# A change to a kernel

A Trainium2 kernel in raw Bass. Each change is traced through the code before it is run; then its result is given, and at the end why.

## The inputs

The reference program's inputs, by name, type and shape:

~~~text
L0_attn_u: float32 [8, 512, 512]
L0_attn_in_proj_w: float32 [2368, 512]
L0_attn_conv_w: float32 [1280, 4]
L0_attn_conv_b: float32 [1280]
L0_attn_dt_bias: float32 [64]
L0_attn_A_log: float32 [64]
L0_attn_D: float32 [64]
L0_attn_norm_weight: float32 [1024]
L0_attn_out_proj_w: float32 [512, 1024]
L0_ffn_gate_up_packed: int32 [2816, 64]
L0_ffn_gate_up_scales: float16 [4, 2816]
L0_ffn_down_packed: int32 [512, 176]
L0_ffn_down_scales: float16 [11, 512]
~~~

## The kernel

This version passes the check below. Parts that the changes do not touch are left out, as marked.

~~~python
from contextlib import ExitStack
import numpy as np
import concourse.bass as bass
from concourse import mybir
ALU = mybir.AluOpType
ACT = mybir.ActivationFunctionType
AX = mybir.AxisListType
F32 = mybir.dt.float32
F16 = mybir.dt.float16
BF16 = mybir.dt.bfloat16
I32 = mybir.dt.int32
U16 = mybir.dt.uint16
RMAX = bass.bass_isa.ReduceOp.max
P = 128
NB = 8
L = 512
DM = 512
KT = DM // P
DI = 1024
CT = DI // P
NH = 64
HD = DI // NH
NS = 128
NP = NH // 2
CH = 64
NC = L // CH
NG = 4
LH = L // 2
SLOTS = NC * NG
TT = L // P
TAPS = 4
IN_COLS = NH + 2 * NS + 2 * DI
FI = 1408
# ... lines 34 to 40 stand in the diff
SPLIT_SLOT = {k + 1: (k,) for k in range(KT)}
DEC = 352
NEG = -1.0e30
LOG1P = [2.0 / (2 * k + 1) for k in range(8)]
HEAD = ["a0", "z1", "z2", "e0", "a1", "e1", "z3", "a2", "a3", "e2", "z4", "z5", "z6", "z7"]
TAIL = {"pro": ["x7", "z0"] + HEAD, "body": ["x7", "z0", "o3", "q3"] + HEAD, "last": ["o3", "q3"]}
# ... lines 47 to 51 left out
CONV_TILES = ["B", "C"] + [f"x{i}" for i in range(CT)]
# ... lines 53 to 55 left out
def need(eng, sem, value):
    if isinstance(value, int) and value <= 0:
        return
    eng.wait_ge(sem, value)
def banks_of(uses):
    return [i % 2 for i in range(len(uses))]
class Stage:
    def __init__(self, kind, b):
        self.kind = kind
        self.scan = b if kind != "pro" else None
        self.proj = {"pro": 0, "body": b + 1, "last": None}[kind]
        uses = {"pro": PRO_USES, "body": BODY_USES, "last": LAST_USES}
        uses = {k: u + [(SLOTS, name) for name in TAIL[k] if name[0] not in "ae" and name != "q3"] for k, u in uses.items()}
        self.uses, self.tail = uses[kind], TAIL[kind]
        pro, body = [[banks_of(uses[k]).count(i) for i in range(2)] for k in ("pro", "body")]
        self.base = [0, 0] if kind == "pro" else [b * body[i] + pro[i] for i in range(2)]
    def bank(self, name):
        at = [u for _, u in self.uses].index(name)
        banks = banks_of(self.uses)
        count = self.base[banks[at]] + banks[:at].count(banks[at])
        return banks[at], count, count + 1
    def at(self, slot):
        return [u for s, u in self.uses if s == slot]
    def before(self):
        return Stage("pro", 0) if isinstance(self.scan, int) and self.scan == 0 else Stage("body", self.scan - 1)
    def last_z(self):
        found = [self.bank(f"z{i}") for i in (CT - 2, CT - 1)]
        assert found[0][0] != found[1][0]
        return [(bk, full) for bk, _, full in found]
class Chain:
    def __init__(self, eng, sem, per, b):
        self.eng, self.sem, self.per, self.base, self.k = eng, sem, per, b * per, 0
    def step(self, ins, then=None):
        self.k += 1
        ins.then_inc(self.sem, 1)
        self.eng.wait_ge(self.sem, self.base + self.k)
        if then:
            then(self.eng)
    def end(self):
        assert self.k == self.per, (self.k, self.per)
def build(nc, u_t, u_tok, w_in_t, conv_w, conv_b, dt_bias, a_log, d_skip, norm_w, w_out_t,
          gu_words, gu_scales, dn_words, dn_scales, all_scales, c_sel, c_rhs, c_lhs, c_dec, c_ident, c_mask,
          c_shift, out, nb=NB):
    ctx = ExitStack()
    with ctx:
        def sem(name):
            return ctx.enter_context(nc.semaphore(name))
        cs_dram = nc.dram_tensor("cs_dram", [nb, 3 * NH, L], BF16, kind="Internal")
        ld_dram = nc.dram_tensor("ld_dram", [nb, 3, NP, 2, L], BF16, kind="Internal")
        x1_dram = nc.dram_tensor("x1_dram", [nb * L, DM], F32, kind="Internal")
        gu_dram = nc.dram_tensor("gu_dram", [2, KT, P, 2 * FI], F16, kind="Internal")
        dn_dram = nc.dram_tensor("dn_dram", [2, P, FT, DM], F16, kind="Internal")
# ... lines 108 to 114 left out
        ident = keep("ident", [P, P])
        half = keep("half", [P, 1])
        w_in_scale, w_in_undo = scal[:, 0:1], scal[:, 1:2]
        gu_in_scale, dn_in_scale = scal[:, 2:3], scal[:, 3:4]
        gate_undo, up_undo, down_undo = scal[:, 4:5], scal[:, 5:6], scal[:, 6:7]
        scratch1 = scal[:, 7:8]
        p1 = ExitStack()
        def sb(name, shape, dt=F32):
# ... lines 123 to 136 stand in the diff
        decay = sb("decay", [P, NG, CT, CH])
        mix = sb("mix", [P, NG, CT, CH])
        xpad = sb("xpad", [P, 2, NP, 2 * HD])
        xend = sb("xend", [P, NP, 2 * HD])
        state = sb("state", [P, DI])
# ... lines 142 to 145 left out
        yoff = sb("yoff", [P, CT, CH])
        y = sb("y", [P, 2, CT, CH])
        sq = sb("sq", [P, CT, CH])
# ... lines 149 to 162 stand in the diff
        cw = sb("cw", [P, 2 + CT, TAPS])
        cws = sb("cws", [P, 2 + CT, TAPS])
        cb = sb("cb", [P, 2 + CT])
        dskip = sb("dskip", [P, CT])
        normw = sb("normw", [P, CT])
        dtbias = sb("dtbias", [NH, 1])
        aneg = sb("aneg", [P, 1])
# ... lines 170 to 174 left out
        utmp = sb("utmp", [P, 2])
        msv = sb("msv", [P, TT])
        rinv = sb("rinv", [P, TT])
# ... lines 178 to 184 stand in the diff
        fw_scale = sb("fw_scale", [P, 2, DEC], F16)
        fw_mag = sb("fw_mag", [P, DEC], I32)
        fw_sign = sb("fw_sign", [P, DEC], I32)
        fw_w = sb("fw_w", [P, DEC])
# ... lines 189 to 196 stand in the diff
        gu_hi = sb2("gu_hi", [P, KT, 2 * FI], F16)
        gu_lo = sb2("gu_lo", [P, KT, 2 * FI], F16)
        dn_hi = sb2("dn_hi", [P, FT, DM], F16)
        dn_lo = sb2("dn_lo", [P, FT, DM], F16)
        xa = sb2("xa", [P, TT, DM])
        xt_hi = sb2("xt_hi", [P, KT, L], F16)
        xt_lo = sb2("xt_lo", [P, KT, L], F16)
# ... lines 204 to 216 left out
        p2.close()
        def bank(name):
            return ctx.enter_context(nc.psum_tensor(name, [P, 512], F32))
# ... lines 220 to 228 stand in the diff
        csp_in = sem("csp_in")
        parts_out = sem("parts_out")
        x1_out = [sem("x1_out0"), sem("x1_out1")]
        fw_in = [sem("fw_in0"), sem("fw_in1")]
        fw_out = [sem("fw_out0"), sem("fw_out1")]
        fw_chain = sem("fw_chain")
        fw_done = sem("fw_done")
        pro_dve = sem("pro_dve")
        pro_act = sem("pro_act")
        pro_pool = sem("pro_pool")
        u_max = sem("u_max")
# ... lines 240 to 243 left out
        in_full = [sem("in_full0"), sem("in_full1")]
        q3_full = sem("q3_full")
        q3_free = sem("q3_free")
        in_free = [sem("in_free0"), sem("in_free1")]
        tap3 = sem("tap3")
        conv_chain = sem("conv_chain")
        silu_done = sem("silu_done")
        dt_act = sem("dt_act")
        dt_dve = sem("dt_dve")
        t_full = sem("t_full")
        t_free = sem("t_free")
        d_full = sem("d_full")
        e_done = sem("e_done")
# ... lines 257 to 261 left out
        s_add = sem("s_add")
# ... lines 263 to 266 left out
        y_done = sem("y_done")
# ... lines 268 to 274 left out
        gw_in = sem("gw_in")
        xa_in = sem("xa_in")
        xr_in = [sem("xr_in0"), sem("xr_in1")]
        tr_full = sem("tr_full")
        xh_done = sem("xh_done")
        xl_done = sem("xl_done")
        g_full = sem("g_full")
        up_full = sem("up_full")
# ... lines 283 to 288 left out
        ms_done = sem("ms_done")
        ri_done = sem("ri_done")
        o_chain = sem("o_chain")
# ... lines 292 to 305 stand in the diff
        @block.sync
        def _(sp):
# ... lines 308 to 317 left out
            def store_parts(b):
                sp.wait_ge(dt_dve, (b + 1) * DT_STEPS)
                settled(sp)
                for half_ in range(2):
                    t, row = slice(half_ * LH, (half_ + 1) * LH), half_ * NH
                    sp.dma_start(cs_dram[b].rearrange("(r q) t -> q r t", r=3)[:, :, t], cs_parts[row:row + NH, :, :])\
                      .then_inc(parts_out, 16)
# ... lines 325 to 351 left out
            def load_fw(b, k):
                kind, i = fw_units[k]
# ... lines 354 to 356 left out
                if kind == "g":
                    cols = bass.ds(b * SLICE_G, DEC)
                    loads = (words, gu_words[:, cols]), (scales, gu_scales[:, cols])
                else:
                    cols = bass.ds(b * SLICE_D + i * (SLICE_D // 2), SLICE_D // 2)
                    loads = [(dst.rearrange("p (g n) -> p g n", g=FT), src[:, :, cols])
                             for dst, src in ((words, dn_words), (scales, dn_scales))]
                for dst, src in loads:
                    sp.dma_start(dst, src).then_inc(fw_in[k % 2], 16)
            def store_fw(b, k):
                kind, i = fw_units[k]
                sp.wait_ge(fw_done, b * 6 + k + 1)
                settled(sp)
                for part, w in enumerate((fw_hi, fw_lo)):
                    if kind == "g":
                        sp.dma_start(gu_dram[part, i][:, bass.ds(b * SLICE_G, DEC)], w[:, k % 2, :]).then_inc(fw_out[k % 2], 16)
                    else:
                        cols = bass.ds(b * SLICE_D + i * (SLICE_D // 2), SLICE_D // 2)
                        sp.dma_start(dn_dram[part][:, :, cols], w[:, k % 2, :].rearrange("p (g n) -> p g n", g=FT)).then_inc(fw_out[k % 2], 16)
# ... lines 376 to 378 left out
                store_fw(b, k)
            def load_head(b):
# ... lines 381 to 386 stand in the diff
                load_res(b, 1)
                load_fw(b, 0)
                load_fw(b, 1)
                for n in range(SLOTS):
# ... lines 391 to 396 stand in the diff
                        store_parts(b + 1)
                    if n == 30 and st.proj is not None:
                        load_head(b + 1)
                    for k, part in DECODE_AT[st.kind].get(n, []):
                        if part == 3:
                            next_fw(b, k)
                    for tt in range(2):
                        if f"o{tt}" in st.at(n):
                            store_x1(b, tt)
                            load_res(b, tt + 2)
                    if "o2" in st.at(n):
                        store_x1(b, 2)
# ... lines 409 to 428 stand in the diff
            load_head(0)
            body(Stage("body", 0))
            with sp.Fori(1, nb - 1) as i:
# ... lines 432 to 448 stand in the diff
                sp.dma_start(xr[:, tt % 2, :], x1_dram[bass.ds(f * L + tt * P, P), :]).then_inc(xr_in[tt % 2], 16)
            def ffn(f, last):
# ... lines 451 to 454 left out
                for tt in range(TT):
                    sp.wait_ge(o_done, f * TT + tt + 1)
                    settled(sp)
                    sp.dma_start(out[bass.ds(f * L + tt * P, P), :], xr[:, tt % 2, :]).then_inc(out_out[tt % 2], 16)
# ... lines 459 to 464 left out
            for k in range(2):
                sp.wait_ge(out_out[k], nb * 32)
        @block.tensor
        def _(pe):
            mm, tr = nc.tensor.matmul, nc.tensor.transpose
            def project(st, name):
                bk, free, _ = st.bank(name)
# ... lines 472 to 477 stand in the diff
                for k in range(KT):
                    for j, (w, u) in enumerate(passes):
                        last = mm(ps_in[bk][0:m, :], w[:, k, col:col + m], u[:, k, :],
                                  start=(k == 0 and j == 0), stop=(k == KT - 1 and j == 2))
                last.then_inc(in_full[bk], 1)
            def square_sum(st, tt):
                pe.wait_ge(sum_chain, (st.scan * NC + 2 * tt + 2) * 3)
                if tt == TT - 1:
                    pe.wait_ge(y1_done, (st.scan + 1) * 7)
                    mm(ps_yo[:, 0:1], ssum[:, tt * P:(tt + 1) * P], ones[:, :], start=True, stop=True).then_inc(q3_full, 1)
                    return
                bk, free, _ = st.bank(f"q{tt}")
                need(pe, in_free[bk], free)
                mm(ps_in[bk][:, 0:1], ssum[:, tt * P:(tt + 1) * P], ones[:, :], start=True, stop=True)\
                    .then_inc(in_full[bk], 1)
            def out_proj(st, tt):
                bk, free, _ = st.bank(f"o{tt}")
                pe.wait_ge(gate_done, st.scan * NC + 2 * tt + 2)
# ... lines 496 to 550 left out
            def from_before(b, c):
                pe.wait_ge(s_add, b * 14 + 2 * c)
# ... lines 553 to 557 left out
            def new_state(b, c):
                pe.wait_ge(xe_done, b * SLOTS + NG * c + NG)
                need(pe, s_add, b * 14 + 2 * c)
                need(pe, y1_done, b * 7 + c)
                if c == 0:
                    need(pe, q3_free, b)
                for h2, to in enumerate((ps_s, ps_yo)):
# ... lines 565 to 570 stand in the diff
                    c, g = n // NG, n % NG
                    if n + 3 < SLOTS:
                        exponents(b, n + 3)
                    if c + 1 < NC:
# ... lines 575 to 578 left out
                    within(b, n)
                    if g == 1 and c > 0:
# ... lines 581 to 586 stand in the diff
                    elif name[0] == "e":
# ... lines 588 to 610 stand in the diff
                for m in range(FT):
                    for off, banks, full, used in ((0, ps_g, g_full, sg_done), (FI, ps_u, up_full, hf_done)):
                        need(pe, used, f * FT + m - 1)
                        col = off + m * P
                        for k in range(KT):
                            for j, (w, x) in enumerate(((gu_hi, xt_hi), (gu_hi, xt_lo), (gu_lo, xt_hi))):
# ... lines 617 to 624 stand in the diff
                        if tt == 0:
                            pe.wait_ge(hh_done, f * FT + k + 1)
                            pe.wait_ge(hl_done, f * FT + k + 1)
                        for j, (h, w) in enumerate(((h_hi, dn_hi), (h_hi, dn_lo), (h_lo, dn_hi))):
                            last = mm(ps_n[tt % 2][:, :], h[:, k, t], w[:, k, :],
                                      start=(k == 0 and j == 0), stop=(k == FT - 1 and j == 2))
# ... lines 631 to 641 stand in the diff
            ffn(nb - 1, True)
        @block.scalar
        def _(act):
            ac = nc.scalar.activation
            def split_hi(b, before, tiles):
                act.wait_ge(u_scale, (b + 1) * 5)
                if before is not None:
                    for bk, count in before.last_z():
                        act.wait_ge(in_full[bk], count)
                for k in tiles:
                    ac(u_hi[:, k, :], u32[:, k, :], ACT.Identity, scale=uscale[:, 0:1]).then_inc(u_hi_done, 1)
            def take_dt(st):
                bk, _, full = st.bank("dt")
                act.wait_ge(in_full[bk], full)
# ... lines 656 to 659 left out
                last.then_inc(in_free[bk], 1)
# ... lines 661 to 663 left out
            def ln_dt(b):
                act.wait_ge(dt_dve, b * DT_STEPS + 15)
                ac(dtc[:, :], dta[:, :], ACT.Ln).then_inc(dt_act, 1)
            def take_conv(st, name):
                m = CONV_TILES.index(name)
                bk, _, full = st.bank(name)
                act.wait_ge(in_full[bk], full)
# ... lines 671 to 673 left out
            def silu_all(st):
                b = st.proj
                bk, _, count = st.bank(CONV_TILES[-1])
                act.wait_ge(in_free[bk], count)
                need(act, t_full, b * 32)
                need(act, yo_full, b * 7)
                need(act, xd_done, b * NC)
                ac(bc[:, :, :], pre[:, 0:2, :], ACT.Silu).then_inc(silu_done, 1)
                for h in range(2):
                    ac(xs[:, 4 * h:4 * h + 4, :], pre[:, 2 + 4 * h:6 + 4 * h, :], ACT.Silu).then_inc(silu_done, 1)
# ... lines 684 to 689 stand in the diff
                    act.wait_ge(sq_done, (st.scan + 1) * NC)
                ac(zg[:, int(name[1]), :], ps_in[bk][:, :], ACT.Silu, scale=uundo[:, 0:1]).then_inc(in_free[bk], 1)
            def use_in(st, slot):
                for name in st.at(slot):
# ... lines 694 to 697 left out
            def aux(b, c, at):
                use = AUX_ORDER[at]
                act.wait_ge(t_full, b * 32 + c * 4 + at + 1)
                if use < 2:
# ... lines 702 to 704 left out
                    for h2 in range(2):
                        rows = slice(h2 * CH, (h2 + 1) * CH)
                        src = ps_t[0:CH, :].rearrange("p (q h d) -> p q h d", h=2, d=HD)[:, :, h2, :]
# ... lines 708 to 724 left out
            def exp_group(b, n):
# ... lines 726 to 728 left out
                ac(decay[:, n % NG, :, :].rearrange("p a b -> p (a b)"), ps_d[n % 2][:, :], ACT.Exp).then_inc(e_done, 1)
            def body(st):
                b = st.scan
                for n in range(SLOTS):
# ... lines 733 to 742 left out
                    if st.proj is not None and n == 7:
                        exp_dt(st.proj)
# ... lines 745 to 752 stand in the diff
                    order.remove("z3")
                    order.insert(order.index("z4"), "z3")
                for name in order:
                    if name in CONV_TILES:
                        take_conv(st, name)
                        if st.kind == "body":
                            square(st.scan, NC - 1)
                        silu_all(st)
                    elif name[0] == "a":
                        aux(st.proj, 0, int(name[1]))
                    elif name[0] == "e":
# ... lines 764 to 796 stand in the diff
                        act.wait_ge(g_full, f * FT + m + 1)
                        need(act, hf_done, f * FT + m - 1)
                        ac(sg[:, m % 2, :], ps_g[m % 2][:, :], ACT.Silu, scale=gate_undo).then_inc(sg_done, 1)
                    if m >= 1:
                        act.wait_ge(hf_done, f * FT + m)
# ... lines 802 to 809 stand in the diff
                    ac(junk[:, :], ps_n[tt % 2][:, :], ACT.Square, scale=down_undo,
                       accum_out=ss2[:, tt % 2:tt % 2 + 1]).then_inc(ss_done, 1)
# ... lines 812 to 820 stand in the diff
            ffn(nb - 1, True)
        @block.vector
        def _(dve):
            v = nc.vector
            def measure_u(b):
                dve.wait_ge(u_in, (b + 1) * 16)
                need(dve, u_all, b)
                v.tensor_reduce(umax[:, :], u32[:, :, :], AX.XY, ALU.max, apply_absolute_value=True).then_inc(u_max, 1)
            def scale_u(b, before):
                ch = Chain(dve, u_scale, 5, b)
                dve.wait_ge(u_all, b + 1)
                if before is not None:
                    for bk, count in before.last_z():
                        dve.wait_ge(in_free[bk], count)
# ... lines 835 to 847 left out
            def taps(st, name):
                m = CONV_TILES.index(name)
                bk, _, _ = st.bank(name)
                at = st.proj * 20 + 2 * m
# ... lines 852 to 864 left out
            def dt_second(b, part):
                ch = Chain(dve, dt_dve, DT_STEPS, b)
                ch.k = DT_PART[part]
                if part == 0:
                    dve.wait_ge(dt_act, b * 2 + 1)
                    ch.step(v.tensor_scalar(dtc[:, :], dtb[:, :], 2.0, None, ALU.add))
                    ch.step(v.reciprocal(dtd[:, :], dtc[:, :]))
                elif part == 1:
                    ch.step(v.tensor_tensor(dtb[:, :], dtb[:, :], dtd[:, :], ALU.mult))
                    ch.step(v.tensor_tensor(dtc[:, :], dtb[:, :], dtb[:, :], ALU.mult))
                    ch.step(v.tensor_scalar(dtd[:, :], dtc[:, :], LOG1P[7], LOG1P[6], ALU.mult, ALU.add))
                    ch.step(v.tensor_tensor(dtd[:, :], dtd[:, :], dtc[:, :], ALU.mult))
                elif part == 2:
                    for k in range(5, 0, -1):
                        ch.step(v.scalar_tensor_tensor(dtd[:, :], dtd[:, :], LOG1P[k], dtc[:, :], ALU.add, ALU.mult))
                elif part == 3:
                    ch.step(v.scalar_tensor_tensor(dtd[:, :], dtd[:, :], LOG1P[0], dtb[:, :], ALU.add, ALU.mult))
                    ch.step(v.scalar_tensor_tensor(dtd[:, :], dta[:, :], 0.0, dtd[:, :], ALU.max, ALU.add))
                    ch.step(v.tensor_scalar(dta[:, :], dtd[:, :], 1e-18, None, ALU.max))
                    ch.step(v.tensor_scalar(dtb[:, :], dtd[:, :], aneg[:, 0:1], None, ALU.mult))
                else:
                    ch.step(v.tensor_tensor_scan(dte[:, :], mask[:, :], dtb[:, :], 0.0, ALU.mult, ALU.add))
                    need(dve, parts_out, b * 96)
                    ch.step(v.tensor_copy(cs_parts[:, 0, :], dte[:, :]))
                    ch.step(v.tensor_tensor(dtf[:, :], dte[:, :], cs_parts[:, 0, :], ALU.subtract))
                    ch.step(v.tensor_copy(cs_parts[:, 1, :], dtf[:, :]))
                    v.tensor_tensor(cs_parts[:, 2, :], dtf[:, :], cs_parts[:, 1, :], ALU.subtract)
                assert part == 4 or ch.k == DT_PART[part + 1]
            def dt_third(b):
                ch = Chain(dve, dt_dve, DT_STEPS, b)
                ch.k = 20
                dve.wait_ge(dt_act, b * 2 + 2)
                ch.step(v.tensor_tensor(dtc[:, :], dtc[:, :], dte[:, :], ALU.subtract))
                ch.step(v.tensor_copy(ld_parts[:, 0, :], dtc[:, :]))
                ch.step(v.tensor_tensor(dtf[:, :], dtc[:, :], ld_parts[:, 0, :], ALU.subtract))
                ch.step(v.tensor_copy(ld_parts[:, 1, :], dtf[:, :]))
                ch.step(v.tensor_tensor(ld_parts[:, 2, :], dtf[:, :], ld_parts[:, 1, :], ALU.subtract))
                ch.end()
# ... lines 903 to 963 left out
            def mean_square(st, tt):
                if tt == TT - 1:
                    full, count, free, src = q3_full, st.scan + 1, q3_free, ps_yo
                else:
                    bk, _, count = st.bank(f"q{tt}")
                    full, free, src = in_full[bk], in_free[bk], ps_in[bk]
# ... lines 970 to 972 left out
            def norm_tile(st, tt):
                b = st.scan
                bk, _, full = st.bank(f"o{tt}")
# ... lines 976 to 981 left out
                v.scalar_tensor_tensor(res[:, i, :], ps_in[bk][:, :], rinv[:, tt:tt + 1], res[:, i, :],
                                       ALU.mult, ALU.add).then_inc(in_free[bk], 1)
                dve.wait_ge(in_free[bk], full)
# ... lines 985 to 987 left out
            def norm_tile_end(st, tt):
                b, i = st.scan, tt % 2
                dve.wait_ge(rstd_done, b * TT + tt + 1)
                v.tensor_scalar(res[:, i, :], res[:, i, :], mv[:, i, 0:1], rstd[:, i:i + 1],
                                ALU.subtract, ALU.mult).then_inc(x1_done, 1)
            def use_in(st, slot):
                for name in st.at(slot):
# ... lines 995 to 997 left out
                        mean_square(st, int(name[1]))
                    elif name[0] == "o":
# ... lines 1000 to 1005 stand in the diff
                mixing(b, 1)
                for n in range(SLOTS):
                    c, g = n // NG, n % NG
                    if n == 0 and st.proj is not None:
                        scale_u(st.proj, st.before())
# ... lines 1011 to 1026 left out
                    if st.proj is not None:
                        if n == 6:
                            dt_first(st)
                        if n in DT_SLOT:
                            dt_second(st.proj, DT_SLOT[n])
                        if n == 23:
                            dt_third(st.proj)
                    for k, part in DECODE_AT[st.kind].get(n, []):
                        decode(b, k, part)
# ... lines 1036 to 1041 stand in the diff
                norm_tile_end(st, TT - 1)
# ... lines 1043 to 1056 stand in the diff
            assert ch.k == MAXES_READY
            dve.wait_ge(pro_pool, 2)
            ch.step(v.tensor_scalar(maxes[:, :], maxes_all[:, :], 1e-30, None, ALU.max))
# ... lines 1060 to 1066 left out
            v.tensor_scalar(up_undo, inv2[:, 1:2], 2.0 ** -31, None, ALU.mult)
            ch.step(v.tensor_scalar(scratch1, pow2[:, 1:2], pow2[:, 1:2], 0.5, ALU.mult, ALU.mult))
            assert ch.k == W_SCALED
# ... lines 1070 to 1104 stand in the diff
                    dve.wait_ge(sg_done, f * FT + m + 1)
                    need(dve, hh_done, f * FT + m - 1)
# ... lines 1107 to 1114 stand in the diff
                    dve.wait_ge(ss_done, f * TT + tt + 1)
                    v.tensor_scalar(ms2[:, i:i + 1], ss2[:, i:i + 1], 1.0 / DM, 1e-6, ALU.mult, ALU.add).then_inc(ms_done, 1)
                    dve.wait_ge(ri_done, f * TT + tt + 1)
                    ch.step(v.tensor_scalar(rk2[:, i:i + 1], ri2[:, i:i + 1], down_undo, None, ALU.mult))
                    dve.wait_ge(xr_in[i], f * 32 + 16 * (tt // 2) + 16)
                    ch.step(v.scalar_tensor_tensor(xr[:, i, :], ps_n[i][:, :], rk2[:, i:i + 1], xr[:, i, :],
                                                   ALU.mult, ALU.add))
                    ch.step(v.bn_stats(bn2[:, i, :], xr[:, i, :]), settled)
                    ch.step(v.bn_aggr(mv2[:, i, :], bn2[:, i, :]))
                    v.tensor_scalar(mv2[:, i, 1:2], mv2[:, i, 1:2], 1e-5, None, ALU.add).then_inc(o_chain, 1)
                    dve.wait_ge(rs_done, f * TT + tt + 1)
                    v.tensor_scalar(xr[:, i, :], xr[:, i, :], mv2[:, i, 0:1], rs2[:, i:i + 1],
                                    ALU.subtract, ALU.mult).then_inc(o_done, 1)
# ... lines 1128 to 1136 stand in the diff
            ffn(nb - 1, True)
        @block.gpsimd
        def _(pool):
            g_ = nc.gpsimd
            def reduce_u(b):
                pool.wait_ge(u_max, b + 1)
# ... lines 1143 to 1145 left out
            def to_end(b, n):
                c, g = n // NG, n % NG
                pool.wait_ge(e_done, b * SLOTS + n + 1)
                pool.wait_ge(t_free, b * 32 + c * 4 + 3)
# ... lines 1150 to 1268 left out
    zs, xb, ds = w_in[:DI], w_in[DI:2 * DI + 2 * NS], w_in[2 * DI + 2 * NS:]
# ... lines 1270 to 1272 left out
    sel = np.zeros((2, NH, CT, P), np.float32)
# ... lines 1274 to 1287 left out
    mask = np.broadcast_to(np.arange(LH) % CH != 0, (P, LH))
# ... lines 1289 to 1296 left out
        "a_log": c(np.tile(a_log[heads], 2)[:, None]),
# ... lines 1298 to 1313 left out
~~~

## The check

Each version is built for the chip and then run in the instruction-level simulator with its race detector on. The run must end, and the outputs must be finite and agree with the reference within bounds. A version can fail by a data race, a semaphore race, a deadlock, NaN or inf, wrong values, a read of memory that it has not written, or a refusal by the build. The simulator fills memory that was never written with NaN and refuses most reads of bytes that still belong to an earlier tile.

## Change 1, to the kernel above

~~~diff
--- before.py
+++ after.py
@@ -34,7 +34,10 @@
 FT = FI // P
 GU_SCALES = KT * 2 * FI // P
 ALL_SCALES = GU_SCALES + FT * DM // P
-MAXES_READY, W_SCALED, PRO_DVE, PRO_ACT = 2, 6, 7, 1 + KT
+MAXES_READY, W_SCALED = 2, 6
+XB_COLS = NH + 2 * NS + DI
+W_BLOCKS = [(0, NH + 2 * NS)] + [(NH + 2 * NS + i * 4 * P, 4 * P) for i in range(2 * DI // (4 * P))]
+W_NEEDED = {"dt": 1, "x0": 2, "x4": 3, "z0": 4, "z4": 5}
 DT_STEPS = 25
 DT_PART = [1, 3, 7, 12, 16]
 DT_SLOT = {9: 0, 11: 1, 13: 2, 17: 3, 19: 4}
@@ -123,14 +126,22 @@
             return p1.enter_context(nc.sbuf_tensor(name, shape, dt))
         w_hi = sb("w_hi", [P, KT, IN_COLS], F16)
         w_lo = sb("w_lo", [P, KT, IN_COLS], F16)
+        pre = sb("pre", [P, 2 + CT, L])
+        u32 = sb("u32", [P, KT, L])
+        u_hi = sb("u_hi", [P, KT, L], F16)
+        u_lo = sb("u_lo", [P, KT, L], F16)
+        dta = sb("dta", [P, LH])
+        dtb = sb("dtb", [P, LH])
+        dtc = sb("dtc", [P, LH])
+        dtd = sb("dtd", [P, LH])
+        dte = sb("dte", [P, LH])
+        dtf = sb("dtf", [P, LH])
+        cs_parts = sb("cs_parts", [P, 3, LH], BF16)
+        ld_parts = sb("ld_parts", [P, 3, LH], BF16)
         w_out = sb("w_out", [P, CT, DM])
-        pre = sb("pre", [P, 2 + CT, L])
         bc = sb("bc", [P, 2, L])
         xs = sb("xs", [P, CT, L])
         zg = sb("zg", [P, CT, L])
-        u32 = sb("u32", [P, KT, L])
-        u_hi = sb("u_hi", [P, KT, L], F16)
-        u_lo = sb("u_lo", [P, KT, L], F16)
         res = sb("res", [P, 2, DM])
         rhs_d = sb("rhs_d", [P, 2, NP, CH], BF16)
         lhs_d = sb("lhs_d", [P, 2, NG, 2 * CH], BF16)
@@ -149,14 +160,6 @@
         ssum = sb("ssum", [P, L])
         cs12 = sb("cs12", [P, L], BF16)
         cs3 = sb("cs3", [NH, L], BF16)
-        cs_parts = sb("cs_parts", [P, 3, LH], BF16)
-        ld_parts = sb("ld_parts", [P, 3, LH], BF16)
-        dta = sb("dta", [P, LH])
-        dtb = sb("dtb", [P, LH])
-        dtc = sb("dtc", [P, LH])
-        dtd = sb("dtd", [P, LH])
-        dte = sb("dte", [P, LH])
-        dtf = sb("dtf", [P, LH])
         sel = sb("sel", [P, CT, P], BF16)
         sel_dec = sb("sel_dec", [6, 2, P], BF16)
         mask = sb("mask", [P, LH], BF16)
@@ -178,7 +181,7 @@
         bn = sb("bn", [P, 2, 6])
         mv = sb("mv", [P, 2, 2])
         rstd = sb("rstd", [P, 2])
-        wmax = sb("wmax", [P, KT])
+        wmax = sb("wmax", [P, 2 * KT])
         scales_once = sb("scales_once", [P, ALL_SCALES], F16)
         shift = sb("shift", [P, 2], I32)
         fw_words = sb("fw_words", [P, 2, DEC], I32)
@@ -189,8 +192,12 @@
         fw_hi = sb("fw_hi", [P, 2, DEC], F16)
         fw_lo = sb("fw_lo", [P, 2, DEC], F16)
         p1.close()
-        rooms = [(pre, 0), (pre, IN_COLS), (zg, 0), (xs, 0)]
-        w_src = [t[:, :, :].rearrange("p a b -> p (a b)")[:, at:at + IN_COLS] for t, at in rooms]
+        rooms = [(xs, k * XB_COLS) for k in range(KT - 1)] + [(pre, (CT - 1) * L)]
+        w_xb, w_z = [[t[:, :, :].rearrange("p a b -> p (a b)")[:, at:at + n] for t, at in rooms_]
+                     for n, rooms_ in ((XB_COLS, rooms), (DI, [(zg, k * DI) for k in range(KT)]))]
+        assert (KT - 1) * XB_COLS <= CT * L and XB_COLS <= 3 * L
+        def w_src(k, col, n):
+            return w_xb[k][:, col:col + n] if col < XB_COLS else w_z[k][:, col - XB_COLS:col - XB_COLS + n]
         p2 = ExitStack()
         def sb2(name, shape, dt=F32):
             return p2.enter_context(nc.sbuf_tensor(name, shape, dt))
@@ -220,9 +227,15 @@
         ps_in = [bank("ps_in0"), bank("ps_in1")]
         ps_d = [bank("ps_d0"), bank("ps_d1")]
         ps_t, ps_s, ps_yd, ps_yo = bank("ps_t"), bank("ps_s"), bank("ps_yd"), bank("ps_yo")
+        small_in = sem("small_in")
         const_in = sem("const_in")
         passed = sem("passed")
-        w_in_in = sem("w_in_in")
+        w_xb_in = sem("w_xb_in")
+        w_z_in = [sem(f"w_z_in{k}") for k in range(KT)]
+        w_out_in = sem("w_out_in")
+        w_out_done = sem("w_out_done")
+        w_hi_done = sem("w_hi_done")
+        w_lo_done = sem("w_lo_done")
         u_in = sem("u_in")
         res_in = [sem("res_in0"), sem("res_in1")]
         rq_in = [sem("rq_in0"), sem("rq_in1")]
@@ -292,14 +305,16 @@
         rs_done = sem("rs_done")
         o_done = sem("o_done")
         out_out = [sem("out_out0"), sem("out_out1")]
-        N_CONST = 16 * 17
+        W_STEPS = 2 * KT + 2
+        N_GW = 16 * (W_STEPS + 4)
+        N_SMALL, N_CONST = 16 * 5, 16 * 11
         SLICE_G, SLICE_D = 2 * FI // NB, DM // NB
         assert SLICE_G == DEC and FT * SLICE_D == 2 * DEC
         fw_units = [("g", i) for i in range(KT)] + [("d", i) for i in range(2)]
         DECODE_AT = {"body": {21: [(0, 0), (0, 1)], 25: [(0, 2), (0, 3)], 27: [(1, 0), (1, 1)], 29: [(1, 2), (1, 3)]},
                      "last": {n: [(n // 4, n % 4)] for n in range(24)}}
         DECODE_LATE = {"body": [2, 3, 4, 5], "last": []}
-        ps_g, ps_u, ps_t2, ps_n = ps_in, ps_d, [ps_t, ps_s], [ps_yd, ps_yo]
+        ps_g, ps_u, ps_t2, ps_n = ps_d, ps_in, [ps_t, ps_s], [ps_yd, ps_yo]
         block = ctx.enter_context(nc.Block())
         def settled(eng):
             eng.sem_inc(passed, 1)
@@ -381,6 +396,46 @@
                 load_cs(b)
                 load_rows(b, 0)
                 load_rows(b, 1)
+            def room_free(last):
+                for bk, full in last.before().last_z():
+                    sp.wait_ge(in_full[bk], full)
+                sp.wait_ge(silu_done, nb * 3)
+                sp.wait_ge(u_max, nb + 1)
+                sp.wait_ge(parts_out, nb * 96)
+            def load_weights(step):
+                if step < 2 * KT:
+                    part, k = divmod(step, KT)
+                    cols = slice(0, SLICE_G * (nb - 1))
+                    sp.dma_start((gu_hi, gu_lo)[part][:, k, cols], gu_dram[part, k][:, cols]).then_inc(gw_in, 16)
+                else:
+                    part, cols = step - 2 * KT, slice(0, SLICE_D * (nb - 1))
+                    sp.dma_start((dn_hi, dn_lo)[part][:, :, cols], dn_dram[part][:, :, cols]).then_inc(gw_in, 16)
+            def load_last_slices():
+                for part in range(2):
+                    cols = slice(SLICE_G * (nb - 1), SLICE_G * nb)
+                    sp.dma_start((gu_hi, gu_lo)[part][:, :, cols], gu_dram[part].rearrange("k p n -> p k n")[:, :, cols])\
+                      .then_inc(gw_in, 16)
+                    cols = slice(SLICE_D * (nb - 1), SLICE_D * nb)
+                    sp.dma_start((dn_hi, dn_lo)[part][:, :, cols], dn_dram[part][:, :, cols]).then_inc(gw_in, 16)
+            def load_xa(f):
+                need(sp, tr_full, f * KT)
+                settled(sp)
+                sp.dma_start(xa[:, :, :], x1_dram[bass.ds(f * L, L), :].rearrange("(t p) n -> p t n", p=P)).then_inc(xa_in, 16)
+            def ahead(st, n):
+                if n == 2:
+                    room_free(st)
+                    for k in range(2):
+                        sp.wait_ge(fw_out[k], (nb - 1) * 3 * 32)
+                if 2 <= n < 2 + W_STEPS:
+                    load_weights(n - 2)
+                if n == 2 + W_STEPS:
+                    for k in range(2):
+                        sp.wait_ge(x1_out[k], 32)
+                    load_xa(0)
+                if n == 26:
+                    for k in range(2):
+                        sp.wait_ge(fw_out[k], nb * 3 * 32)
+                    load_last_slices()
             def body(st):
                 b = st.scan
                 load_res(b, 0)
@@ -391,6 +446,8 @@
                     c = n // NG + 2
                     if n == 8 and st.proj is not None:
                         load_u(b + 2, True)
+                    if st.kind == "last":
+                        ahead(st, n)
                     if n % NG == 1 and c < NC:
                         load_rows(b, c)
                     if n == 25 and st.proj is not None:
@@ -409,20 +466,24 @@
                 store_x1(b, 3)
                 for k in DECODE_LATE[st.kind]:
                     next_fw(b, k)
+            for k in range(KT):
+                sp.dma_start(w_xb[k], w_in_t[k * P:(k + 1) * P, 0:XB_COLS]).then_inc(w_xb_in, 16)
             load_u(0, False)
+            small = [(scales_once[:, :], all_scales), (cw[:, :, :], conv_w), (cb[:, :], conv_b),
+                     (dtbias[:, :], dt_bias), (aneg[:, :], a_log)]
+            later = [(dskip[:, :], d_skip), (normw[:, :], norm_w), (sel[:, :, :], c_sel),
+                     (sel_dec[:, :, :], c_dec), (ident[:, :], c_ident), (mask[:, :], c_mask), (shift[:, :], c_shift)]
+            later += [(rhs_d[6:94, i, :, :], c_rhs) for i in range(2)]
+            later += [(lhs_d[:94, i, :, :], c_lhs) for i in range(2)]
+            for dst, src in small:
+                sp.dma_start(dst, src).then_inc(small_in, 16)
             for k in range(KT):
-                sp.dma_start(w_src[k], w_in_t[k * P:(k + 1) * P, :]).then_inc(w_in_in, 16)
-            consts = [(cw[:, :, :], conv_w), (cb[:, :], conv_b), (dtbias[:, :], dt_bias), (aneg[:, :], a_log),
-                      (dskip[:, :], d_skip), (normw[:, :], norm_w), (sel[:, :, :], c_sel),
-                      (sel_dec[:, :, :], c_dec), (ident[:, :], c_ident), (mask[:, :], c_mask), (shift[:, :], c_shift),
-                      (w_out[:, :, :], w_out_t.rearrange("(k p) n -> p k n", p=P))]
-            consts += [(rhs_d[6:94, i, :, :], c_rhs) for i in range(2)]
-            consts += [(lhs_d[:94, i, :, :], c_lhs) for i in range(2)]
-            for dst, src in consts:
+                sp.dma_start(w_z[k], w_in_t[k * P:(k + 1) * P, XB_COLS:IN_COLS]).then_inc(w_z_in[k], 16)
+            for dst, src in later:
                 if src.dtype == U16:
                     src = src.bitcast(BF16)
                 sp.dma_start(dst, src).then_inc(const_in, 16)
-            sp.dma_start(scales_once[:, :], all_scales).then_inc(const_in, 16)
+            sp.dma_start(w_out[:, :, :], w_out_t.rearrange("(k p) n -> p k n", p=P)).then_inc(w_out_in, 16)
             load_u(1, True)
             sp.wait_ge(const_in, N_CONST)
             store_parts(0)
@@ -432,17 +493,7 @@
                 body(Stage("body", i))
             body(Stage("last", nb - 1))
             for k in range(2):
-                sp.wait_ge(fw_out[k], nb * 3 * 32)
                 sp.wait_ge(x1_out[k], nb * 32)
-            for part, w in enumerate((gu_hi, gu_lo)):
-                sp.dma_start(w[:, :, :], gu_dram[part].rearrange("k p n -> p k n")).then_inc(gw_in, 16)
-            def load_xa(f):
-                need(sp, tr_full, f * KT)
-                settled(sp)
-                sp.dma_start(xa[:, :, :], x1_dram[bass.ds(f * L, L), :].rearrange("(t p) n -> p t n", p=P)).then_inc(xa_in, 16)
-            load_xa(0)
-            for part, w in enumerate((dn_hi, dn_lo)):
-                sp.dma_start(w[:, :, :], dn_dram[part]).then_inc(gw_in, 16)
             def load_xr(f, tt):
                 need(sp, out_out[tt % 2], f * 32 + 16 * (tt // 2))
                 settled(sp)
@@ -472,6 +523,9 @@
                 if name == "dt":
                     pe.wait_ge(u_hi_done, (st.proj + 1) * KT)
                     pe.wait_ge(u_lo_done, (st.proj + 1) * KT)
+                if st.kind == "pro" and name in W_NEEDED:
+                    pe.wait_ge(w_hi_done, KT * W_NEEDED[name])
+                    pe.wait_ge(w_lo_done, KT * W_NEEDED[name])
                 need(pe, in_free[bk], free)
                 col, m = IN_COL[name], (NH if name == "dt" else P)
                 passes = [(w_hi, u_hi), (w_hi, u_lo), (w_lo, u_hi)]
@@ -565,6 +619,13 @@
                     rows = slice(h2 * CH, (h2 + 1) * CH)
                     mm(to[:, :].rearrange("p (q d) -> p q d", d=HD), gb[rows, c % 2, CH:CH + NS], xend[rows, :, h2 * HD:(h2 + 1) * HD],
                        start=True, stop=True).then_inc(s_full, 1)
+            def turn(f, tiles):
+                pe.wait_ge(xa_in, 16 * (f + 1))
+                for i in tiles:
+                    need(pe, xl_done, f * KT + i - 1)
+                    for t in range(TT):
+                        last = tr(ps_t2[i % 2][:, t * P:(t + 1) * P], xa[:, t, i:DM:KT], ident[:, :])
+                    last.then_inc(tr_full, 1)
             def body(st):
                 b = st.scan
                 for n in range(SLOTS):
@@ -581,6 +642,10 @@
                         from_before(b, c)
                 tail(st)
             def tail(st):
+                if st.kind == "last":
+                    pe.wait_ge(t_free, nb * 32)
+                    pe.wait_ge(s_add, nb * 14)
+                    turn(0, range(KT))
                 for name in st.tail:
                     if name[0] == "a":
                         aux(st.proj, 0, int(name[1]))
@@ -588,23 +653,15 @@
                         exponents(st.proj, int(name[1]))
                     else:
                         use(st, name)
-            pe.wait_ge(const_in, N_CONST)
-            pe.wait_ge(pro_dve, PRO_DVE)
-            pe.wait_ge(pro_act, PRO_ACT)
             pro = Stage("pro", 0)
             use_in(pro, 0)
+            pe.wait_ge(const_in, N_CONST)
             tail(pro)
+            pe.wait_ge(w_out_done, 1)
             body(Stage("body", 0))
             with pe.Fori(1, nb - 1) as i:
                 body(Stage("body", i))
             body(Stage("last", nb - 1))
-            def turn(f):
-                pe.wait_ge(xa_in, 16 * (f + 1))
-                for i in range(KT):
-                    need(pe, xl_done, f * KT + i - 1)
-                    for t in range(TT):
-                        last = tr(ps_t2[i % 2][:, t * P:(t + 1) * P], xa[:, t, i:DM:KT], ident[:, :])
-                    last.then_inc(tr_full, 1)
             def gate_up(f):
                 pe.wait_ge(xh_done, (f + 1) * KT)
                 pe.wait_ge(xl_done, (f + 1) * KT)
@@ -617,8 +674,13 @@
                                 last = mm(banks[m % 2][:, :], w[:, k, col:col + P], x[:, k, :],
                                           start=(k == 0 and j == 0), stop=(k == KT - 1 and j == 2))
                         last.then_inc(full, 1)
-            def down(f):
+            def turn_next(f, last, tiles):
+                if not last:
+                    turn(f + 1, tiles)
+            def down(f, final):
                 for tt in range(TT):
+                    if tt == 1:
+                        turn_next(f, final, (2, 3))
                     need(pe, o_chain, (f * TT + tt - 1) * 5 - 3)
                     t = slice(tt * P, (tt + 1) * P)
                     for k in range(FT):
@@ -631,11 +693,16 @@
                     last.then_inc(dn_full, 1)
             def ffn(f, last):
                 gate_up(f)
-                if not last:
-                    turn(f + 1)
-                down(f)
-            turn(0)
-            pe.wait_ge(gw_in, 64)
+                turn_next(f, last, (0, 1))
+                down(f, last)
+            end = Stage("last", nb - 1)
+            pe.wait_ge(e_done, nb * SLOTS)
+            for name in ("o2", "o3"):
+                bk, _, full = end.bank(name)
+                pe.wait_ge(in_free[bk], full)
+            pe.wait_ge(y_done, nb * NC)
+            pe.wait_ge(q3_free, nb)
+            pe.wait_ge(gw_in, N_GW)
             ffn(0, False)
             with pe.Fori(1, nb - 1) as f:
                 ffn(f, False)
@@ -684,6 +751,8 @@
             def take_z(st, name):
                 bk, _, full = st.bank(name)
                 act.wait_ge(in_full[bk], full)
+                if st.kind == "pro" and name == "z0":
+                    act.wait_ge(w_lo_done, KT * len(W_BLOCKS))
                 if st.kind == "body" and name == "z0":
                     ob, _, ofull = st.bank("o3")
                     act.wait_ge(in_full[ob], ofull)
@@ -745,8 +814,16 @@
                     if st.proj is not None and n == 20:
                         ln_dt(st.proj)
                 tail(st)
+            def turn(f, tiles):
+                for i in tiles:
+                    act.wait_ge(tr_full, f * KT + i + 1)
+                    if i == 0:
+                        need(act, up_full, f * FT)
+                    ac(xt_hi[:, i, :], ps_t2[i % 2][:, :], ACT.Copy, scale=1024.0).then_inc(xh_done, 1)
             def tail(st):
                 if st.kind == "last":
+                    act.wait_ge(dt_dve, nb * DT_STEPS)
+                    turn(0, range(KT))
                     square(st.scan, NC - 1)
                 order = list(st.tail)
                 if "z3" in order:
@@ -764,33 +841,37 @@
                         exp_group(st.proj, int(name[1]))
                     elif name[0] == "z":
                         take_z(st, name)
-            act.wait_ge(const_in, N_CONST)
-            act.wait_ge(pro_pool, 1)
+            def weights_hi(block):
+                col, n = W_BLOCKS[block]
+                for k in range(KT):
+                    ac(w_hi[:, k, col:col + n], w_src(k, col, n), ACT.Identity, scale=w_in_scale).then_inc(w_hi_done, 1)
+            act.wait_ge(small_in, N_SMALL)
             ac(aneg[:, :], aneg[:, :], ACT.Exp).then_inc(pro_act, 1)
             act.wait_ge(pro_dve, W_SCALED)
-            for k in range(KT):
-                ac(w_hi[:, k, :], w_src[k], ACT.Identity, scale=w_in_scale).then_inc(pro_act, 1)
+            weights_hi(0)
             split_hi(0, None, range(KT))
+            weights_hi(1)
             pro = Stage("pro", 0)
             take_dt(pro)
             exp_dt(0)
-            act.wait_ge(pro_dve, PRO_DVE)
             take_conv(pro, "B")
             take_conv(pro, "C")
-            ln_dt(0)
+            weights_hi(2)
             for i in range(CT - 1):
+                if i == 5:
+                    act.wait_ge(w_lo_done, KT * 3)
                 take_conv(pro, f"x{i}")
+                if i == 2:
+                    ln_dt(0)
+                if i in (3, 5):
+                    weights_hi(i // 2 + 2)
+            act.wait_ge(const_in, N_CONST)
+            act.wait_ge(pro_pool, 1)
             tail(pro)
             body(Stage("body", 0))
             with act.Fori(1, nb - 1) as i:
                 body(Stage("body", i))
             body(Stage("last", nb - 1))
-            def turn(f):
-                for i in range(KT):
-                    act.wait_ge(tr_full, f * KT + i + 1)
-                    if i == 0:
-                        need(act, up_full, f * FT)
-                    ac(xt_hi[:, i, :], ps_t2[i % 2][:, :], ACT.Copy, scale=1024.0).then_inc(xh_done, 1)
             def hidden(f):
                 for m in range(FT + 1):
                     if m < FT:
@@ -802,8 +883,10 @@
                         if m == 1:
                             need(act, dn_full, f * TT)
                         ac(h_hi[:, m - 1, :], hf[:, (m - 1) % 2, :], ACT.Copy).then_inc(hh_done, 1)
-            def squares(f):
+            def squares(f, last):
                 for tt in range(TT):
+                    if tt == 1 and not last:
+                        turn(f + 1, (2, 3))
                     act.wait_ge(dn_full, f * TT + tt + 1)
                     need(act, ms_done, f * TT + tt - 1)
                     need(act, ss_done, f * TT + tt)
@@ -812,9 +895,10 @@
             def ffn(f, last):
                 hidden(f)
                 if not last:
-                    turn(f + 1)
-                squares(f)
-            turn(0)
+                    turn(f + 1, (0, 1))
+                squares(f, last)
+            for k in range(2):
+                act.wait_ge(x1_out[k], nb * 32)
             ffn(0, False)
             with act.Fori(1, nb - 1) as f:
                 ffn(f, False)
@@ -1000,6 +1084,11 @@
                         if int(name[1]) == TT - 1:
                             mean_square(st, TT - 1)
                         norm_tile(st, int(name[1]))
+            def turn(f, tiles):
+                for i in tiles:
+                    dve.wait_ge(xh_done, f * KT + i + 1)
+                    v.scalar_tensor_tensor(xt_lo[:, i, :], ps_t2[i % 2][:, :], 1024.0, xt_hi[:, i, :],
+                                           ALU.mult, ALU.subtract).then_inc(xl_done, 1)
             def body(st):
                 b = st.scan
                 mixing(b, 0)
@@ -1036,6 +1125,9 @@
                 y_all(b, NC - 1)
                 norm_tile_end(st, TT - 2)
                 use_in(st, SLOTS - 1)
+                if st.kind == "last":
+                    dve.wait_ge(parts_out, nb * 96)
+                    turn(0, range(KT))
                 use_in(st, SLOTS)
                 if st.proj is not None:
                     measure_u(b + 2)
@@ -1043,14 +1135,17 @@
                 for k in DECODE_LATE[st.kind]:
                     for part in range(4):
                         decode(b, k, part)
-            ch = Chain(dve, pro_dve, PRO_DVE, 0)
+            ch = Chain(dve, pro_dve, W_SCALED, 0)
             v.memset(ones[:, :], 1.0)
             v.memset(half[:, :], -0.5)
-            dve.wait_ge(const_in, N_CONST)
+            dve.wait_ge(w_xb_in, KT * 16)
+            for k in range(KT):
+                v.tensor_reduce(wmax[:, k:k + 1], w_xb[k], AX.X, ALU.max, apply_absolute_value=True)
             measure_u(0)
-            dve.wait_ge(w_in_in, KT * 16)
-            for j, src in enumerate(w_src):
-                v.tensor_reduce(wmax[:, j:j + 1], src, AX.X, ALU.max, apply_absolute_value=True)
+            for k in range(KT):
+                dve.wait_ge(w_z_in[k], 16)
+                v.tensor_reduce(wmax[:, KT + k:KT + k + 1], w_z[k], AX.X, ALU.max, apply_absolute_value=True)
+            dve.wait_ge(small_in, N_SMALL)
             v.tensor_reduce(maxes[:, 1:2], scales_once[:, 0:GU_SCALES], AX.X, ALU.max)
             ch.step(v.tensor_reduce(maxes[:, 2:3], scales_once[:, GU_SCALES:ALL_SCALES], AX.X, ALU.max))
             ch.step(v.tensor_reduce(maxes[:, 0:1], wmax[:, :], AX.X, ALU.max))
@@ -1070,35 +1165,42 @@
             v.tensor_scalar(down_undo, scratch1, pow2[:, 2:3], None, ALU.mult)
             dve.wait_ge(pro_act, 1)
             v.tensor_scalar(aneg[:, :], aneg[:, :], -1.0, None, ALU.mult)
-            for k in range(CT):
-                v.tensor_scalar(w_out[:, k, :], w_out[:, k, :], normw[:, k:k + 1], None, ALU.mult)
-            for k in range(KT):
-                dve.wait_ge(pro_act, 2 + k)
-                ins = v.scalar_tensor_tensor(w_lo[:, k, :], w_src[k], w_in_scale, w_hi[:, k, :],
-                                             ALU.mult, ALU.subtract)
-            ch.step(ins)
-            ch.end()
+            assert ch.k == W_SCALED
+            def weights_lo(block):
+                col, n = W_BLOCKS[block]
+                for k in range(KT):
+                    dve.wait_ge(w_hi_done, KT * block + k + 1)
+                    v.scalar_tensor_tensor(w_lo[:, k, col:col + n], w_src(k, col, n), w_in_scale,
+                                           w_hi[:, k, col:col + n], ALU.mult, ALU.subtract).then_inc(w_lo_done, 1)
             scale_u(0, None)
+            weights_lo(0)
             split_lo(0, range(KT))
+            weights_lo(1)
             pro = Stage("pro", 0)
             dt_first(pro)
-            for part in range(len(DT_PART)):
-                dt_second(0, part)
             taps(pro, "B")
+            dt_second(0, 0)
             taps(pro, "C")
-            dt_third(0)
+            dve.wait_ge(const_in, N_CONST)
+            dt_second(0, 1)
+            weights_lo(2)
             for i in range(CT):
+                if i < 3:
+                    dt_second(0, 2 + i)
+                if i == 3:
+                    dt_third(0)
                 taps(pro, f"x{i}")
+                if i in (3, 5):
+                    weights_lo(i // 2 + 2)
             measure_u(1)
+            dve.wait_ge(w_out_in, 16)
+            for k in range(CT):
+                last = v.tensor_scalar(w_out[:, k, :], w_out[:, k, :], normw[:, k:k + 1], None, ALU.mult)
+            last.then_inc(w_out_done, 1)
             body(Stage("body", 0))
             with dve.Fori(1, nb - 1) as i:
                 body(Stage("body", i))
             body(Stage("last", nb - 1))
-            def turn(f):
-                for i in range(KT):
-                    dve.wait_ge(xh_done, f * KT + i + 1)
-                    v.scalar_tensor_tensor(xt_lo[:, i, :], ps_t2[i % 2][:, :], 1024.0, xt_hi[:, i, :],
-                                           ALU.mult, ALU.subtract).then_inc(xl_done, 1)
             def hidden(f):
                 for m in range(FT):
                     dve.wait_ge(up_full, f * FT + m + 1)
@@ -1107,8 +1209,10 @@
                     need(dve, hl_done, f * FT + m - 1)
                     v.scalar_tensor_tensor(hf[:, m % 2, :], ps_u[m % 2][:, :], up_undo, sg[:, m % 2, :],
                                            ALU.mult, ALU.mult).then_inc(hf_done, 1)
-            def norms(f):
+            def norms(f, last):
                 for tt in range(TT):
+                    if tt == 1 and not last:
+                        turn(f + 1, (2, 3))
                     i = tt % 2
                     ch = Chain(dve, o_chain, 20, f)
                     ch.k = 5 * tt
@@ -1128,9 +1232,8 @@
             def ffn(f, last):
                 hidden(f)
                 if not last:
-                    turn(f + 1)
-                norms(f)
-            turn(0)
+                    turn(f + 1, (0, 1))
+                norms(f, last)
             ffn(0, False)
             with dve.Fori(1, nb - 1) as f:
                 ffn(f, False)
~~~

### Trace

1. The hunks, in diff order.
- Constants: PRO_DVE and PRO_ACT go; XB_COLS = 1344, five W_BLOCKS and W_NEEDED arrive.
- SBUF: pre, u32, u_hi, u_lo, dta..dtf, cs_parts and ld_parts move ahead of w_out; wmax widens to 8.
- Rooms: w_xb in xs and pre, w_z in zg.
- Semaphores: small_in, w_xb_in, w_z_in[4], w_out_in, w_out_done, w_hi_done, w_lo_done.
- Counts: N_GW, N_SMALL, N_CONST; ps_g and ps_u swap banks.
- SP: phase-2 weights and xa load during the last stage; the initial loads are split.
- PE: waits per weight block, an early turn(0), a split turn, new waits before ffn.
- ACT and DVE: block-wise weight splitting, a reordered prologue, an early turn(0), a split turn.

2. Room sizes. xs holds 8*512 = 4096 elements and three w_xb need 4032. The fourth starts at pre element 3584 and ends at 4928 of 5120. zg takes 4*1024 = 4096. W_BLOCKS are (0,320), (320,512), (832,512), (1344,512), (1856,512); block 2 ends at 1344 and the last at 2368 = IN_COLS, so no block straddles xb and z. The IN_COL order is left out.

3. Who overwrites a room before DVE has read it? pre element 3584 is tile 7, which is x5. ACT does `if i == 5: act.wait_ge(w_lo_done, KT * 3)`, i.e. 12, which covers blocks 0 to 2. xs is written by silu_all after x7, later on ACT. zg is first written at z0 after `w_lo_done` reaches 20. All three are covered, and the wmax reads precede W_SCALED.

4. PE in the prologue. dt waits for 4, x0 for 8, x4 for 12, z0 for 16, z4 for 20 on both semaphores. ACT and DVE raise these in block order, four each. Each matmul reads finished columns.

5. Can the interleaving deadlock? ACT: hi0, split_hi, hi1, dt, exp_dt, B, C, hi2, x0..x2, ln_dt, x3, hi3, x4, wait 12, x5, hi4, x6. DVE: lo0, split_lo, lo1, dt_first, B, part 0, C, part 1, lo2, part 2, x0, part 3, x1, part 4, x2, dt_third, x3, lo3. ln_dt needs dt_dve 15, reached in part 3 (starts at 12) before taps x1; dt_third needs ln_dt, which follows ACT's x2. PE's x2 needs only the tile two places back. lo4 follows taps x5 and needs hi4, which follows ACT's x5. z0 then gets its 20. No cycle shows.

6. Initial counts. small has 5 DMAs, 80. later has 7+2+2 = 11, 176 = N_CONST. w_xb_in is 64 and each w_z_in is 16. mask is first used in part 4, after DVE waits for const_in; normw also. aneg's negation has no increment of its own, yet scale_u's chained waits follow it before aneg is read; the Trainium skill says the DVE queue is strict FIFO and a semaphore removes the stale read. w_out gets its DMA wait, then w_out_done from the last scaling before PE body 0.

7. Phase-2 addresses against phase 1, in bytes per partition. Phase 1: w_hi 0-18944, w_lo to 37888, pre to 58368, u32 to 66560, u_hi to 70656, u_lo to 74752, dta..dtf to 80896, cs_parts to 82432, ld_parts to 83968. Phase 2: gu_hi to 22528, gu_lo to 45056, dn_hi to 56320, dn_lo to 67584, xa to 75776, xt_hi to 79872, xt_lo to 83968. The early-written set ends exactly where w_out begins.

8. Are those old readers finished at last-stage n = 2? `last_z` in_full of stage nb-2 ends projection, so w and u_hi/u_lo are free. `silu_done >= nb*3` ends pre. measure_u runs for 0..nb, so `u_max >= nb + 1` ends u32. `parts_out >= nb*96` follows dt_third, so dt buffers and parts are idle. ACT additionally waits for dt_dve nb*25 before xt_hi, DVE for parts_out before xt_lo. All closed.

9. DRAM reads ahead. Loads take gu columns 0..2463 and dn 0..447 after SP's wait at n = 2 for fw_out to reach (nb-1)*96, a wait that comes before SP issues any last-stage store (first at n = 3). Last-stage stores write 2464..2815 and 448..511, disjoint bytes. At n = 26 SP waits for nb*96; the last unit is stored at n = 23. The gw_in total is (8+2+4)*16 = 224 = N_GW. xa reads block 0 of x1_dram, and x1_out at 32 per parity covers its two tiles each.

10. Early turn(0). PE waits for t_free nb*32 and s_add nb*14, so ps_t and ps_s are idle. Tiles 2 and 3 wait for xl_done 1 and 2. ACT waits for tr_full, DVE for xh_done.

11. Could this turn deadlock? ACT puts turn(0) before square(NC-1). PE needs chunk 7's sum only for q3, in the tail after its turn. DVE's turn follows y_all(NC-1) and norm_tile_end(2), which waits for rstd_done of tile 2. If rstd of tile 2 were issued behind the sum of chunk 7 on its engine, a cycle would form; that order is in left-out lines. Printed lines show nothing of the kind: o2 is consumed inside the slots and q3 and o3 are in the tail.

12. Bank swap. ps_g is ps_d, so PE waits for e_done nb*SLOTS; ps_u is ps_in, so PE waits for in_free of o2 and o3. ps_n takes y_done nb*NC and q3_free nb. Every bank's last reader is covered, which matters because the Trainium skill says colliding engines on a bank and quadrant raise an error.

13. Split turn in ffn. Tiles 0,1 follow gate_up(f), and tiles 2,3 precede tt = 1 on all three engines. ACT's i = 0 waits for up_full (f+1)*FT, so xt is no longer read. PE's tile 2 waits for xl_done (f+1)*4+1, from DVE before its norms(f). For f = 1, load_xa(2) needs tr_full 8, raised in down(0). The counts stay 4 per f. ACT also waits for x1_out nb*32 before it writes sg.

14. Weighing. The riskiest new access is the phase-2 load over w, pre, u and dt buffers during the last stage; room_free closes it. The remaining doubt is the unseen rstd order and how SP must settle after compute waits. No printed line gives a failure, so a pass is the forecast.

Verdict before the run: it passes the check (chance of passing: 72 in 100).

### Result

The version passed the check.

## Why change 1 passed

A near version deadlocked:

~~~text
DeadlockException: Deadlock detected!
simulate(): machine quiescent with 52 timeline(s) still parked — deadlock:
  core 0 I-10884: parked on SemWait { wait: SyncWait { sync_type: semaphore, id: 183, ant_name: Some("ms_done"), wait_mode: sem_ge_imm, wait_value: Some(2), wait_reg: None }, receive_overhead_ns: 35 }
  core 0 I-4709: parked on SemWait { wait: SyncWait { sync_type: semaphore, id: 185, ant_name: Some("o_chain"), wait_mode: sem_ge_imm, wait_value: Some(7), wait_reg: None }, receive_overhead_ns: 29 }
[cut]
~~~

From that version to this one:

~~~diff
--- before.py
+++ after.py
@@ -678,8 +678,8 @@
                 if not last:
                     turn(f + 1, tiles)
-            def down(f, last):
+            def down(f, final):
                 for tt in range(TT):
                     if tt == 1:
-                        turn_next(f, last, (2, 3))
+                        turn_next(f, final, (2, 3))
                     need(pe, o_chain, (f * TT + tt - 1) * 5 - 3)
                     t = slice(tt * P, (tt + 1) * P)
~~~

The change calls `turn_next(f, final, (2, 3))` inside `down`, where the tt loop also assigns `last = mm(...)`. The parameter is named `final`, so at tt = 1 it still holds the flag and PE issues tiles 2 and 3 of the next turn.

In the near version the parameter was `last`. At tt = 1 it already held the matmul of tt = 0, so `if not last` was false (the instruction object being truthy is inferred) and PE skipped the turn. ACT and DVE keep their own flag, because `squares` and `norms` show no rebinding.

In ffn(0), tr_full stops at 4 + 2 = 6. ACT needs 7 for tile 2, so DVE never gets xh_done 7 and never reaches its tt = 1 work. ms_done stays at 1 and o_chain at 5.

The message fits. A wait for ms_done 2 needs tile 1's mean square. A wait for o_chain 7 is PE's `(f * TT + tt - 1) * 5 - 3` at f = 0, tt = 3. Matching the printed ids to engines is likely, since the rest is cut. The rule comes from the code: Python rebinds a parameter inside its function, and each engine must issue its part of the handshake.

The trace in hindsight. Step 13 bears most on the result: "Tiles 2,3 precede tt = 1 on all three engines" is true, and its counts hold, with tr_full 8 reached in `down(0)`. It took PE's call for granted, though, and did not test whether the flag survives `last = mm(...)`, which is the fragile point.

Step 11 rested on the left-out placing of the rstd work; the pass settles that no deadlock arises there in the simulator. Step 2 left the IN_COL order open, and correct values settle that for this check. Step 14's doubt about settling on SP drew no checker report; a chip run is not run.

To carry over. When a change passes a flag into a function that also assigns results in a loop, check that the flag's name is not rebound before its later test, and that every engine in the handshake still issues its part.
